# A change to a kernel

A Trainium2 kernel in raw Bass. Each change is traced through the code before it is run; then its result is given, and at the end why.

## The inputs

From the reference program:

~~~python
kernel_name = 'mk_lm_tower_d1_tok_ids1024_r4_3caafe'
~~~

The reference program's inputs, by name, type and shape:

~~~text
x: int32 [128, 128]
L0_tok_weight: float32 [50257, 256]
L0_attn_Wq: float32 [256, 1024]
L0_attn_bq: float32 [1024]
L0_attn_Wk: float32 [256, 1024]
L0_attn_bk: float32 [1024]
L0_attn_Wv: float32 [256, 1024]
L0_attn_bv: float32 [1024]
L0_attn_Wo: float32 [1024, 256]
L0_attn_bo: float32 [256]
L0_ffn_Wq: float32 [256, 256]
L0_ffn_Wk: float32 [256, 256]
L0_ffn_Wv: float32 [256, 256]
L0_ffn_Wo: float32 [256, 256]
L0_ffn_Wff: float32 [256, 256]
~~~

## The kernel

This version passes the check below. Parts that the changes do not touch are left out, as marked.

~~~python
import concourse.bass as bass
from concourse import mybir
from contextlib import ExitStack
F32 = mybir.dt.float32
F16 = mybir.dt.float16
BF16 = mybir.dt.bfloat16
I32 = mybir.dt.int32
ALU = mybir.AluOpType
ACT = mybir.ActivationFunctionType
AX = mybir.AxisListType
STEPS = 8
SPAN = range(-1, 3)
def tower_kernel(nc, tok, table, wq, bq, wk, bk, wv, bv, wo, bo, wq2, wk2, wv2, wo2, wff, out):
    P = 128
    NSEQ = out.shape[0]
    D = table.shape[1]
    DC = D // P
    H = 16
    HD = wq.shape[1] // H
    HC = wq.shape[1] // P
    HALF = P // 2
    T = 4
    NG = NSEQ // T
    N = T * P
    VW = HD + 2
# ... lines 26 to 28 left out
    WIN = 64
    WS = 64.0
# ... lines 31 to 35 left out
    MASKED = -1e30
# ... lines 37 to 65 left out
    for p, (kind, _, n) in enumerate(STEADY):
# ... lines 67 to 79 left out
        same = [x for x in runs[:here] if BANK[x[1], x[3]] == BANK[kind, n]]
        if not same:
            return None
        when, k, dd, m = same[-1]
        return k, dd + now - when, m
    ctx = ExitStack()
    with ctx:
        def sb(name, shape, dt):
            return ctx.enter_context(nc.sbuf_tensor(name, shape, dt))
        def sem(name):
            return ctx.enter_context(nc.semaphore(name))
        w1_hi = sb("w1_hi", [P, 3, DC, H * HD], F16)
        w1_lo = sb("w1_lo", [P, 3, DC, H * HD], F16)
        wo_hi = sb("wo_hi", [P, HC, D], F16)
        wo_lo = sb("wo_lo", [P, HC, D], F16)
        w2_hi = sb("w2_hi", [P, 3, DC, D], F16)
        w2_lo = sb("w2_lo", [P, 3, DC, D], F16)
        wf_hi = sb("wf_hi", [P, DC, 2 * D], F16)
        wf_lo = sb("wf_lo", [P, DC, 2 * D], F16)
        bias_qk = sb("bias_qk", [P, 2, HC], F32)
        bv_col = sb("bv_col", [P, HC], F32)
        c_all = sb("c_all", [P, D], F32)
        ones_row = sb("ones_row", [1, P], F32)
        ident = sb("ident", [P, P], F32)
        ident_b = sb("ident_b", [P, P], BF16)
        band = sb("band", [P, 2, P], BF16)
        ident_h = sb("ident_h", [P, HALF], BF16)
# ... lines 107 to 114 left out
        h3 = sb("h3", [P, T, D], F32)
# ... lines 116 to 120 left out
        xT_hi = sb("xT_hi", [P, 2, DC, N], F16)
        xT_lo = sb("xT_lo", [P, 2, DC, N], F16)
        x2T_hi = sb("x2T_hi", [P, DC, P], F16)
        x2T_lo = sb("x2T_lo", [P, DC, P], F16)
        q_hi = sb("q_hi", [P, HC, N], F16)
        q_lo = sb("q_lo", [P, HC, N], F16)
        k_hi = sb("k_hi", [P, HC, N], F16)
        k_lo = sb("k_lo", [P, HC, N], F16)
        v_hi = sb("v_hi", [P, T, H, VW], F16)
        v_lo = sb("v_lo", [P, T, H, VW], F16)
        neg_max = sb("neg_max", [P, 2, 2, C4], BF16)
        e_f = sb("e_f", [P, 2, 2, C4, P], F32)
# ... lines 133 to 135 left out
        o_f = sb("o_f", [P, 2, 4, HD], F32)
        oT_hi = sb("oT_hi", [P, T, HC, P], F16)
        oT_lo = sb("oT_lo", [P, T, HC, P], F16)
        qk2 = sb("qk2", [P, 2 * (H * HALF + DH2)], F16)
        qk2T = sb("qk2T", [P, 2, 2, H // 2, P], F16)
# ... lines 141 to 145 left out
        v2n = sb("v2n", [P, 2, H, 2, DH2], F32)
        zT_hi = sb("zT_hi", [P, DC, P], F16)
        zT_lo = sb("zT_lo", [P, DC, P], F16)
        z2 = sb("z2", [P, T, D], F32)
        square = sb("square", [P, 2, D], F32)
        ss = sb("ss", [P, 2, T], F32)
        inv = sb("inv", [P, 3, T], F32)
        y = sb("y", [P, T, D], F32)
# ... lines 154 to 166 stand in the diff
            "p w (h c) -> p w h c", c=2 * DH2)[:, :, 0:2 * H - 1:2, 0:DH2]
# ... lines 168 to 178 stand in the diff
        dve_past = sem("dve_past")
        sp_past = sem("sp_past")
        idx_in = sem("idx_in")
        idx2_in = sem("idx2_in")
        gathered = sem("gathered")
# ... lines 184 to 208 left out
        qk2_zero = sem("qk2_zero")
# ... lines 210 to 217 left out
        high = {kind: sem(f"high_{kind}") for kind in ("x2T", "qk2", "k", "q", "v", "o", "z", "xT")}
# ... lines 219 to 230 left out
            return it * per + (n - d * per)
        def iterations(nc_engine, body):
            for it in range(-1, NG + 2):
                body(it, live_in(it))
# ... lines 235 to 259 stand in the diff
                        sp.dma_start(idx2[:], tok[:, bass.ds(it * T, T)]).then_inc(idx2_in, 16)
                    for d, t in at("qk2", s, live):
                        sp.wait_ge(done["qk2"], count(it, T, d, t + 1))
                        sp.sem_inc(sp_past, 1)
                        ge(sp, s2_ps, count(it, W, d, 2 * t - 2))
                        sp.sem_inc(sp_past, 1)
                        sp.dma_start_transpose(qk2T[:, t % 2].rearrange("p w h n -> p (w h) n"),
                                               qk2[:, 0:2 * H * HALF]).then_inc(qk2_in[t % 2], 16)
                    if s == 5 and 2 in live:
                        ge(sp, out_sum, count(it, 1, 2, 1))
                        sp.sem_inc(sp_past, 1)
                        sp.dma_start(out_q[:, bass.ds(it * T - 2 * T, T), :], y[:]).then_inc(stored, 16)
                    if s == 5 and 1 in live:
                        sp.wait_ge(done["wo"], count(it, T, 1, T))
                        sp.sem_inc(sp_past, 1)
                        ge(sp, out_sum, count(it, 1, 1, 0))
                        sp.sem_inc(sp_past, 1)
                        sp.dma_start(h3[:], h2[:]).then_inc(h3_in, 16)
            iterations(nc.sync, iteration)
            sp.wait_ge(stored, 16 * NG)
# ... lines 280 to 313 stand in the diff
                        ef = e_f[:, w % 2].rearrange("p b c n -> p (b c) n")
                        pool.wait_ge(e_exp, count(it, W, d, w + 1))
                        pool.sem_inc(pool_past, 1)
                        nc.gpsimd.affine_select(out=ef, in_=ef, compare_op=ALU.is_ge, fill=0.0, base=0,
                                                pattern=[[0, 2 * C4], [1, P]], channel_multiplier=-1).then_inc(e_msk0, 1)
                        pool.wait_ge(e_msk0, count(it, W, d, w + 1))
                        pool.sem_inc(pool_past, 1)
                        eh = ef[:, :, WIN:P]
                        nc.gpsimd.affine_select(out=eh, in_=eh, compare_op=ALU.is_ge, fill=0.0, base=0,
                                                pattern=[[0, 2 * C4], [-1, P - WIN]], channel_multiplier=1
# ... lines 324 to 326 left out
                        pool.sem_inc(pool_past, 1)
                        nc.gpsimd.tensor_copy(e_hi[:, w % 2].rearrange("p b c n -> p (b c n)"),
                                              e_f[:, w % 2].rearrange("p b c n -> p (b c n)")).then_inc(e_h, 1)
                        pool.wait_ge(e_h, count(it, W, d, w + 1))
                        nc.gpsimd.tensor_tensor(e_lo[:, w % 2].rearrange("p b c n -> p (b c n)"),
                                                e_f[:, w % 2].rearrange("p b c n -> p (b c n)"),
                                                e_hi[:, w % 2].rearrange("p b c n -> p (b c n)"),
                                                ALU.subtract).then_inc(e_l, 1)
                    if s == 0 and -1 in live:
                        pool.wait_ge(idx_in, count(it, 16, -1, 16))
                        ge(pool, xn_ok, count(it, T, -1, 0))
                        pool.sem_inc(pool_past, 1)
                        for t in range(T):
# ... lines 340 to 345 stand in the diff
                        pool.wait_ge(ln1_rs, count(it, 1, -1, 1))
                        for t in range(T):
                            sh = nc.gpsimd.tensor_scalar(shift[:, 0, t:t + 1], mv[:, 0, t, 0:1], rstd[:, 0, t:t + 1],
                                                         -1.0, ALU.mult, ALU.mult)
                        sh.then_inc(ln1_sh, 1)
                    for d, t in at("wo", s, live):
# ... lines 352 to 355 left out
                        nc.gpsimd.tensor_scalar(shift[:, 1, t:t + 1], mv[:, 1, t, 0:1], rstd[:, 1, t:t + 1], -1.0,
                                                ALU.mult, ALU.mult).then_inc(ln2_sh, 1)
                    if s == 3 and 2 in live:
                        pool.wait_ge(ss_ok, count(it, 2 * T, 2, 2 * T))
                        pool.sem_inc(pool_past, 1)
                        nc.gpsimd.tensor_scalar(inv[:, 0], ss[:, 0], (L2_EPS * WS * WS) ** 2, None,
# ... lines 362 to 365 left out
                        nc.gpsimd.tensor_tensor(ss[:, 1], ss[:, 1], inv[:, 0], ALU.mult).then_inc(nrm, 1)
                        pool.wait_ge(nrm, count(it, 7, 2, 3))
                        nc.gpsimd.tensor_tensor(ss[:, 1], ss[:, 1], inv[:, 0], ALU.mult).then_inc(nrm, 1)
                        pool.wait_ge(nrm, count(it, 7, 2, 4))
                        pool.sem_inc(pool_past, 1)
# ... lines 371 to 375 left out
                        nc.gpsimd.tensor_tensor(inv[:, 2], inv[:, 0], inv[:, 1], ALU.mult).then_inc(nrm, 1)
                    if s == 4 and 0 in live:
                        pool.wait_ge(idx2_in, count(it, 16, 0, 16))
                        ge(pool, done["wo"], count(it, T, 0, 0))
                        pool.sem_inc(pool_past, 1)
# ... lines 381 to 384 left out
                    if s == 5 and 2 in live:
                        pool.wait_ge(gelu_ok, count(it, 1, 2, 1))
                        pool.wait_ge(h3_in, count(it, 16, 2, 16))
                        pool.sem_inc(pool_past, 1)
# ... lines 389 to 412 stand in the diff
                if kind == "xT":
                    nc.scalar.activation(xT_hi[:, (it - d) % 2, :, 2 * n * P:2 * (n + 1) * P].rearrange("p c (t n) -> p t c n", t=2),
                                         b.rearrange("p (t c n) -> p t c n", t=2, c=DC),
                                         ACT.Copy).then_inc(high[kind], 1)
                elif kind == "x2T":
                    nc.scalar.activation(x2T_hi[:].rearrange("p c n -> p (c n)"), b[:, 0:D],
                                         ACT.Copy).then_inc(high[kind], 1)
                elif kind == "z":
                    nc.scalar.activation(zT_hi[:].rearrange("p c n -> p (c n)"), b[:, 0:D],
# ... lines 422 to 427 stand in the diff
                    nc.scalar.activation(v_hi[:, t, e * 8:(e + 1) * 8, 0:HD], b.rearrange("p (h d) -> p h d", d=HD),
                                         ACT.Copy).then_inc(high[kind], 1)
                elif kind == "o":
                    e, t = n // T, n % T
                    nc.scalar.activation(oT_hi[:, t, e * C4:(e + 1) * C4].rearrange("p c n -> p (c n)"), b,
                                         ACT.Copy).then_inc(high[kind], 1)
                elif kind == "qk2":
                    if n == 0:
                        act.wait_ge(qk2_zero, 1)
                    ge(act, qk2_in[(n - 1) % 2], 16 * (2 * (it - d) + (n + 1) // 2))
                    nc.scalar.activation(qk2_highs[:, 0], b[:, 0:D].rearrange("p (h c) -> p h c", c=DH2).unsqueeze(
                        2).broadcast_to([P, H, 2, DH2]), ACT.Copy)
                    nc.scalar.activation(qk2_highs[:, 1], b[:, D:2 * D].rearrange("p (h c) -> p h c", c=DH2).unsqueeze(
                        2).broadcast_to([P, H, 2, DH2]), ACT.Copy).then_inc(high[kind], 1)
                elif kind == "v2":
                    ge(act, v2n_ok, count(it, T, d, n - 1))
                    nc.scalar.activation(v2[:, n % 2], b[:, 0:D], ACT.Copy).then_inc(done[kind], 1)
                elif kind == "wf":
                    ge(act, nrm, count(it, 7, d, 0))
                    ge(act, gelu_ok, count(it, 1, d, 0))
                    for e in range(2):
                        nc.scalar.activation(square[:, e], b[:, e * D:(e + 1) * D], ACT.Square,
                                             accum_out=ss[:, e, n:n + 1]).then_inc(ss_ok, 1)
                    nc.scalar.activation(z2[:, n], b[:, D:2 * D], ACT.Copy).then_inc(done[kind], 1)
            def exp2(it, d, v):
# ... lines 453 to 455 left out
                nc.scalar.activation(f[:, t % 2, c].rearrange("p (b m) n -> p b (m n)", b=2), EF[:], ACT.Exp,
                                     scale=SCALE2).then_inc(f_exp, 2)
            def normed(it, d, t):
                act.wait_ge(ln1_sh, count(it, 1, d, 1))
                ge(act, made["xT"], count(it, T // 2, d, 0))
                nc.scalar.activation(xn[:, t], rows[:, t], ACT.Identity, scale=rstd[:, 0, t:t + 1],
                                     bias=shift[:, 0, t:t + 1]).then_inc(xn_ok, 1)
            def iteration(it, live):
                for s in range(STEPS):
                    for d, v in before(s, live, "s2"):
                        exp2(it, d, v)
                    for kind, d, n in jobs(s, live, 0):
                        if kind != "wo":
                            taken(it, kind, d, n)
                    for d, t in before(s, live, "wo"):
                        act.wait_ge(ln2_sh, count(it, T, d, t + 1))
                        ge(act, made["x2T"], count(it, T, d, t - 1))
                        nc.scalar.activation(x2[:, t % 2], h2[:, t], ACT.Identity, scale=rstd[:, 1, t:t + 1],
# ... lines 474 to 477 left out
                    if s == 4 and 2 in live:
# ... lines 479 to 481 left out
                        for t in range(T):
                            ins = nc.scalar.activation(y[:, t], z2[:, t], ACT.Gelu, scale=inv[:, 2, t:t + 1])
                        ins.then_inc(gelu_ok, 1)
                    for d, w in at("sm", s, live):
                        act.wait_ge(st_ps, count(it, W, d, w + 1))
                        ge(act, e_l, count(it, W, d, w - 1))
                        nc.scalar.activation(e_f[:, w % 2].rearrange("p b c n -> p b (c n)"), AB[:], ACT.Exp,
                                             scale=SCALE1).then_inc(e_exp, 1)
                    for kind, d, n in jobs(s, live, 1):
                        if kind != "pv":
                            taken(it, kind, d, n)
# ... lines 493 to 519 stand in the diff
                b = RG[:, BANK[kind, n]]
                if kind in high:
                    dve.wait_ge(high[kind], count(it, PER[kind], d, n + 1))
                else:
                    dve.wait_ge(made[kind], count(it, PER[kind], d, n + 1))
                if kind == "xT":
                    at_n = slice(2 * n * P, 2 * (n + 1) * P)
                    nc.vector.tensor_tensor(xT_lo[:, (it - d) % 2, :, at_n].rearrange("p c (t n) -> p t c n", t=2),
                                            b.rearrange("p (t c n) -> p t c n", t=2, c=DC),
                                            xT_hi[:, (it - d) % 2, :, at_n].rearrange("p c (t n) -> p t c n", t=2),
                                            ALU.subtract).then_inc(done[kind], 1)
                elif kind in ("x2T", "z"):
                    lo, hi = (x2T_lo, x2T_hi) if kind == "x2T" else (zT_lo, zT_hi)
                    nc.vector.tensor_tensor(lo[:].rearrange("p c n -> p (c n)"), b[:, 0:D],
                                            hi[:].rearrange("p c n -> p (c n)"), ALU.subtract).then_inc(done[kind], 1)
                elif kind in ("k", "q"):
                    lo, hi, w = (k_lo, k_hi, 1) if kind == "k" else (q_lo, q_hi, 0)
                    nc.vector.scalar_tensor_tensor(out=lo[:, n], in0=b, scalar=bias_qk[:, w, n:n + 1],
                                                   in1=hi[:, n], op0=ALU.add, op1=ALU.subtract).then_inc(done[kind], 1)
                elif kind == "v":
                    e, t = n // T, n % T
                    hs = slice(e * 8, (e + 1) * 8)
                    nc.vector.tensor_tensor(v_lo[:, t, hs, 0:HD], b.rearrange("p (h d) -> p h d", d=HD),
                                            v_hi[:, t, hs, 0:HD], ALU.subtract).then_inc(done[kind], 1)
                elif kind == "o":
                    e, t = n // T, n % T
                    cs = slice(e * C4, (e + 1) * C4)
                    nc.vector.tensor_tensor(oT_lo[:, t, cs].rearrange("p c n -> p (c n)"), b,
                                            oT_hi[:, t, cs].rearrange("p c n -> p (c n)"),
                                            ALU.subtract).then_inc(done[kind], 1)
                elif kind == "qk2":
                    nc.vector.tensor_tensor(qk2_lows, b.rearrange("p (w h c) -> p w h c", w=2, c=DH2),
                                            qk2_highs[:, :, :, 0], ALU.subtract).then_inc(done[kind], 1)
                elif kind == "pv":
                    if n % 2 == 0:
                        return
                    pv = pair(n // 2)[:, :, 0:4 * VW].rearrange("p b (g d) -> p b g d", d=VW)
                    nc.vector.reciprocal(rsum[:], pv[:, :, :, HD]).then_inc(o_r, 1)
                    dve.wait_ge(o_r, count(it, W, d, n // 2 + 1))
                    nc.vector.tensor_tensor(o_f[:], pv[:, :, :, 0:HD], rsum[:].unsqueeze(3).broadcast_to([P, 2, 4, HD]),
                                            ALU.mult).then_inc(done[kind], 2)
                elif kind == "wo":
# ... lines 562 to 566 left out
                    nc.vector.scalar_tensor_tensor(out=h2[:, n], in0=b[:, 0:D], scalar=UNSCALE, in1=res1[:, n],
                                                   op0=ALU.mult, op1=ALU.add).then_inc(done[kind], 1)
# ... lines 569 to 571 left out
                    dve.sem_inc(dve_past, 1)
                    nc.vector.bn_aggr(mv[:, 1, n], st6[:, 1, n]).then_inc(ln2_mv, 1)
                    dve.wait_ge(ln2_mv, count(it, T, d, n + 1))
                    nc.vector.tensor_scalar(rstd[:, 1, n:n + 1], mv[:, 1, n, 1:2], LN_EPS, None,
                                            ALU.add).then_inc(ln2_eps, 1)
            def first_norm(it):
# ... lines 578 to 582 left out
                dve.sem_inc(dve_past, 1)
# ... lines 584 to 586 left out
                nc.vector.tensor_scalar(rstd[:, 0], mv[:, 0, :, 1], LN_EPS, None, ALU.add).then_inc(ln1_eps, 1)
            def sums(it, d, v):
                t, c = v // 2, v % 2
                dve.wait_ge(f_exp, count(it, 2 * W, d, 2 * v + 2))
                nc.vector.tensor_reduce(out=sum2[:, t % 2, c * 8:(c + 1) * 8], in_=f[:, t % 2, c], op=ALU.add,
# ... lines 592 to 599 left out
                for e in range(2):
                    half = nc.vector.tensor_tensor(
                        v2n[:, t % 2].rearrange("p (c a b) e d -> p c a b e d", c=2, b=2)[:, :, :, e, e],
                        v2[:, t % 2].rearrange("p (c a b d) -> p c a b d", c=2, b=2, d=DH2)[:, :, :, e],
                        rsum2[:, t % 2].rearrange("p (c b a) -> p c b a", c=2, b=2)[:, :, e].unsqueeze(3).broadcast_to(
                            [P, 2, H // 4, DH2]), ALU.mult)
                half.then_inc(v2n_ok, 1)
            def iteration(it, live):
                for s in range(STEPS):
                    for d, w in at("sm", s, live):
                        dve.wait_ge(sm_ps, count(it, W, d, w + 1))
                        ge(dve, st_ps, count(it, W, d, w - 1))
                        nc.vector.tensor_reduce(out=neg_max[:, w % 2], in_=AB[:].rearrange("p b (c n) -> p b c n", c=C4),
                                                op=ALU.max, axis=AX.X, negate=True).then_inc(m_neg, 1)
                    for kind, d, n in jobs(s, live, 0):
                        if kind in ("x2T", "qk2", "k", "xT"):
# ... lines 616 to 618 left out
                    for kind, d, n in jobs(s, live, 0):
                        if kind == "wo":
# ... lines 621 to 623 left out
                    for d, v in at("s2", s, live):
                        dve.wait_ge(s2_ps, count(it, W, d, v + 1))
                        ge(dve, s2_less, count(it, W, d, v - 1))
                        nc.vector.tensor_reduce(out=neg_max2[:, v % 2], in_=EF[:].rearrange("p b (c n) -> p b c n", c=4),
                                                op=ALU.max, axis=AX.X, negate=True).then_inc(m2_ok, 1)
# ... lines 629 to 634 stand in the diff
            MM, TR = nc.tensor.matmul, nc.tensor.transpose
            SPLIT = ((0, 0), (0, 1), (1, 0))
            def product(dst, a, b):
                n = 0
                for (ah, al), (bh, bl) in zip(a, b):
                    for x, w in ((ah, bh), (ah, bl), (al, bh)):
# ... lines 641 to 664 stand in the diff
                return [(hi[:, w, i, at_n], lo[:, w, i, at_n]) for i in range(DC)]
            def job(it, kind, d, n):
                last = before_on_bank(it, kind, d, n)
                if last is not None:
                    ge(pe, done[last[0]], count(it, PER[last[0]], last[1], last[2] + 1))
                b = RG[:, BANK[kind, n]]
                if kind == "xT":
                    pe.wait_ge(xn_ok, count(it, T, d, 2 * n + 2))
                    for a in range(2 * DC):
                        t, c = 2 * n + a // DC, a % DC
                        ins = TR(b[:, a * P:(a + 1) * P], xn[:, t, c * P:(c + 1) * P], ident[:])
# ... lines 676 to 685 stand in the diff
                elif kind == "pv":
                    w, g = n // 2, n % 2
                    e, t = w // T, w % T
                    if g == 0:
                        pe.wait_ge(e_l, count(it, W, d, w + 1))
                        pe.wait_ge(done["v"], count(it, W, d, w + 1))
                    for j in range(4):
                        ex = (slice(None), w % 2, j % 2, 2 * g + j // 2)
                        h = 8 * e + 4 * g + j
                        ins = product(b[:, j * VW:(j + 1) * VW], [(e_hi[ex], e_lo[ex])], [(v_hi[:, t, h], v_lo[:, t, h])])
                elif kind == "o":
                    pe.wait_ge(done["pv"], count(it, 2 * W, d, 2 * n + 2))
                    of = o_f[:].rearrange("p a g d -> p (a g d)")
                    for c in range(C4):
# ... lines 700 to 705 stand in the diff
                    pe.wait_ge(x2_ok, count(it, T, d, n + 1))
                    for c in range(DC):
# ... lines 708 to 713 stand in the diff
                    ins = product(b[:, 0:D], [(x2T_hi[:, i], x2T_lo[:, i]) for i in range(DC)],
                                  weights(w2_hi, w2_lo, 2, slice(0, D)))
                elif kind == "z":
                    pe.wait_ge(v2n_ok, count(it, T, d, n + 1))
                    for c in range(DC):
                        for e in range(2):
                            for a in range(4):
                                ins = MM(b[2 * DH2 * a:2 * DH2 * (a + 1), c * P:(c + 1) * P],
                                         v2n[:, n % 2, 8 * c + 2 * a + e].rearrange("p e d -> p (e d)"),
# ... lines 723 to 728 stand in the diff
            def for_max(it, d, w):
# ... lines 730 to 735 stand in the diff
                        r = slice(b * HALF, (b + 1) * HALF)
                        MM(AB[:, b].rearrange("p (c n) -> p c n", c=C4)[:, :, g * HALF:(g + 1) * HALF], band[r, g],
                           ident_h[r].unsqueeze(1).broadcast_to([HALF, C4, HALF]), start=g == 0, stop=False,
                           skip_group_check=True)
                for i in range(C4):
                    for b in range(2):
                        ins = MM(AB[:, b, i * P:(i + 1) * P], half(q_hi, e * C4 + i, t, b), half(k_hi, e * C4 + i, t, b),
                                 start=False, stop=i == C4 - 1, skip_group_check=True)
                ins.then_inc(sm_ps, 1)
            def add_max(w, i, rows_b, bank, first):
                r = slice(rows_b * HALF, (rows_b + 1) * HALF)
                at_q = slice(i * P + rows_b * HALF, i * P + (rows_b + 1) * HALF)
                return MM(AB[:, bank, at_q], neg_max[r, w % 2, bank, i:i + 1].broadcast_to([HALF, P]), ident_b[r, r],
                          start=first, stop=False, skip_group_check=True)
            def scores(it, d, w, split):
# ... lines 751 to 756 left out
                for i in range(C4):
                    for n, (x, z) in enumerate(((k_hi, q_hi), (k_hi, q_lo), (k_lo, q_hi))):
                        for b in range(2):
                            ins = MM(AB[:, b, i * P:(i + 1) * P], half(x, e * C4 + i, t, b), half(z, e * C4 + i, t, b),
                                     start=not split and i == 0 and n == 0, stop=False, skip_group_check=True)
                            if i == C4 - 1 and n == 2:
                                ins.then_inc(st_part, 1)
            def scores2(it, d, v):
# ... lines 765 to 768 left out
                for m in range(4):
                    for b in range(2):
                        r = slice(b * HALF, (b + 1) * HALF)
                        ins = MM(EF[:, b, m * P:(m + 1) * P], qk2T[r, t % 2, 1, 4 * c + m], qk2T[r, t % 2, 0, 4 * c + m],
                                 start=m == 0, stop=False, skip_group_check=True)
                ins.then_inc(s2_ps, 1)
            def less_max2(it, d, v):
                pe.wait_ge(m2_ok, count(it, W, d, v + 1))
                for b in range(2):
                    ins = MM(EF[:, b], ident_b[:], neg_max2[:, v % 2, b].unsqueeze(2).broadcast_to([P, 4, P]),
                             start=False, stop=True, skip_group_check=True)
                ins.then_inc(s2_less, 1)
            def iteration(it, live):
                for s in range(STEPS):
# ... lines 783 to 791 left out
                    for d, w in first:
                        if second:
                            pe.wait_ge(st_part, count(it, 2 * W, d, 2 * w + 2))
                        for i in range(C4):
                            for b in range(2):
                                if second:
                                    ins = add_max(w, i, b, 1 - b, False)
                                else:
                                    ins = MM(AB[:, b, i * P:(i + 1) * P],
                                             neg_max[:, w % 2, b, i:i + 1].broadcast_to([P, P]), ident_b[:],
                                             start=False, stop=False, skip_group_check=True)
                        ins.then_inc(st_ps, 1)
                    for kind, d, n in jobs(s, live, 1):
# ... lines 805 to 810 stand in the diff
def kernel(**inputs):
    import numpy as _np
    import concourse.bacc as _bacc
# ... lines 814 to 830 left out
~~~

## The check

Each version is built for the chip and then run in the instruction-level simulator with its race detector on. The run must end, and the outputs must be finite and agree with the reference within bounds. A version can fail by a data race, a semaphore race, a deadlock, NaN or inf, wrong values, a read of memory that it has not written, or a refusal by the build. The simulator fills memory that was never written with NaN and refuses most reads of bytes that still belong to an earlier tile.

## Change 1, to the kernel above

~~~diff
--- before.py
+++ after.py
@@ -154,13 +154,13 @@
         c_row, bo_row = rows_1[:, 0], rows_1[:, 1]
         def flat32(x, pattern):
             return x.rearrange(pattern).bitcast(F32)
-        st_w1 = [flat32(x[:], "p c n -> p (c n)").rearrange("p (c n) -> p c n", c=DC) for x in (q_hi, q_lo, k_hi)]
-        st_wo = flat32(k_lo[:], "p c n -> p (c n)").rearrange("p (c n) -> p c n", c=HC)
-        in_hi = flat32(oT_hi[:], "p t c n -> p (t c n)")
-        in_lo = flat32(oT_lo[:], "p t c n -> p (t c n)")
-        st_w2 = [in_hi[:, i * 512:(i + 1) * 512].rearrange("p (c n) -> p c n", c=DC) for i in range(3)]
-        st_wo2 = in_hi[:, 1536:2048].rearrange("p (c n) -> p c n", c=DC)
-        st_wff, wo2T, st_wf = [in_lo[:, i * 512:(i + 1) * 512].rearrange("p (c n) -> p c n", c=DC) for i in range(3)]
+        early = f[:].rearrange("p t c m n -> p (t c m n)")
+        st_w1 = [x.rearrange("p (c n) -> p c n", c=DC) for x in
+                 (early[:, 0:2048], early[:, 2048:4096], e_f[:].rearrange("p w b c n -> p (w b c n)"))]
+        st_wo = flat32(qk2T[:], "p t w h n -> p (t w h n)").rearrange("p (c n) -> p c n", c=HC)
+        st_w2 = [y[:, 0:2], y[:, 2:4], z2[:, 0:2]]
+        st_wo2 = z2[:, 2:4]
+        st_wff, wo2T, st_wf = h3[:, 0:2], h3[:, 2:4], square
         qk2_highs = qk2[:].rearrange("p (w r) -> p w r", w=2)[:, :, 0:H * HALF].rearrange(
             "p w (h c) -> p w h c", c=HALF)[:, :, :, 0:2 * DH2].rearrange("p w h (i c) -> p w h i c", i=2)
         qk2_lows = qk2[:, 2 * DH2:2 * DH2 + 2 * (H * HALF - 2 * DH2)].rearrange("p (w r) -> p w r", w=2).rearrange(
@@ -168,11 +168,31 @@
         AB = ctx.enter_context(nc.psum_tensor("scores1", [P, 2, 512], F32))
         EF = ctx.enter_context(nc.psum_tensor("scores2", [P, 2, 512], F32))
         RG = ctx.enter_context(nc.psum_tensor("ring", [P, 4, 512], F32))
-        w_in = sem("w_in")
-        w_split = sem("w_split")
-        w_tmp = sem("w_tmp")
-        w_ps = sem("w_ps")
-        w_bias = sem("w_bias")
+        w1_in = [sem(f"w1_in{i}") for i in range(3)]
+        wo_in = sem("wo_in")
+        w2_in = sem("w2_in")
+        wo2_in = sem("wo2_in")
+        wff_in = sem("wff_in")
+        bqk_in = sem("bqk_in")
+        bv_in = sem("bv_in")
+        bo_in = sem("bo_in")
+        w1_high = sem("w1_high")
+        w1_ok = sem("w1_ok")
+        wo_high = sem("wo_high")
+        wo_ok = sem("wo_ok")
+        w2_high = sem("w2_high")
+        w2_ok = sem("w2_ok")
+        wf_high = sem("wf_high")
+        wf_ok = sem("wf_ok")
+        wo2T_ps = sem("wo2T_ps")
+        wo2T_ok = sem("wo2T_ok")
+        wf_ps = sem("wf_ps")
+        wf_f = sem("wf_f")
+        bqk_ok = sem("bqk_ok")
+        c_ps = sem("c_ps")
+        c_row_ok = sem("c_row_ok")
+        c_ps2 = sem("c_ps2")
+        c_ok = sem("c_ok")
         consts = sem("consts")
         cstep = sem("cstep")
         pool_past = sem("pool_past")
@@ -235,25 +255,31 @@
         block = ctx.enter_context(nc.Block())
         @block.sync
         def _(sp):
-            for i, w in enumerate((wq, wk, wv)):
-                sp.dma_start(st_w1[i], w.rearrange("(c p) n -> p c n", p=P)).then_inc(w_in, 16)
-            sp.dma_start(st_wo, wo.rearrange("(c p) n -> p c n", p=P)).then_inc(w_in, 16)
-            for i, w in enumerate((wq2, wk2, wv2)):
-                sp.dma_start(st_w2[i], w.rearrange("(c p) n -> p c n", p=P)).then_inc(w_in, 16)
-            sp.dma_start(st_wo2, wo2.rearrange("(c p) n -> p c n", p=P)).then_inc(w_in, 16)
-            sp.dma_start(st_wff, wff.rearrange("(c p) n -> p c n", p=P)).then_inc(w_in, 16)
-            with nc.allow_non_contiguous_dma(reason="biases, once"):
-                for i, b in enumerate((bq, bk)):
-                    sp.dma_start(bias_qk[:, i, :], b.rearrange("(c p) -> p c", p=P)).then_inc(w_in, 16)
-                sp.dma_start(bv_col[:], bv.rearrange("(c p) -> p c", p=P)).then_inc(w_in, 16)
-            sp.dma_start(bo_row[:], bo.rearrange("(a n) -> a n", a=1)).then_inc(w_in, 16)
-            sp.wait_ge(qk2_zero, 1)
+            def load_weights():
+                def w_rows(w):
+                    return w.rearrange("(c p) n -> p c n", p=P)
+                for i, w in ((1, wk), (0, wq)):
+                    sp.dma_start(st_w1[i], w_rows(w)).then_inc(w1_in[i], 16)
+                sp.dma_start(st_wo2, w_rows(wo2)).then_inc(wo2_in, 16)
+                sp.dma_start(st_wff, w_rows(wff)).then_inc(wff_in, 16)
+                sp.dma_start(st_w1[2], w_rows(wv)).then_inc(w1_in[2], 16)
+                with nc.allow_non_contiguous_dma(reason="biases, once"):
+                    for i, b in enumerate((bq, bk)):
+                        sp.dma_start(bias_qk[:, i, :], b.rearrange("(c p) -> p c", p=P)).then_inc(bqk_in, 16)
+                    sp.dma_start(st_wo, w_rows(wo)).then_inc(wo_in, 16)
+                    sp.dma_start(bv_col[:], bv.rearrange("(c p) -> p c", p=P)).then_inc(bv_in, 16)
+                sp.dma_start(bo_row[:], bo.rearrange("(a n) -> a n", a=1)).then_inc(bo_in, 16)
+                for i, w in enumerate((wq2, wk2, wv2)):
+                    sp.dma_start(st_w2[i], w_rows(w)).then_inc(w2_in, 16)
+                sp.wait_ge(qk2_zero, 1)
             def iteration(it, live):
                 for s in range(STEPS):
                     if s == 0 and -1 in live:
                         ge(sp, gathered, count(it, 16 * T, -1, 0))
                         sp.sem_inc(sp_past, 1)
                         sp.dma_start(idx[:], tok[:, bass.ds(it * T + T, T)]).then_inc(idx_in, 16)
+                        if it == -1:
+                            load_weights()
                     if s == 2 and 0 in live:
                         ge(sp, gathered2, count(it, 16 * T, 0, 0))
                         sp.sem_inc(sp_past, 1)
@@ -280,34 +306,36 @@
         @block.gpsimd
         def _(pool):
             nc.gpsimd.memset(ident[:], 0.0).then_inc(cstep, 1)
-            nc.gpsimd.memset(band[:], 0.0).then_inc(cstep, 1)
-            pool.wait_ge(cstep, 2)
+            pool.wait_ge(cstep, 1)
             nc.gpsimd.affine_select(out=ident[:], in_=ident[:], compare_op=ALU.not_equal, fill=1.0, base=0,
                                     pattern=[[-1, P]], channel_multiplier=1).then_inc(cstep, 1)
-            for b in range(2):
-                for g in range(2):
-                    x = band[b * HALF:(b + 1) * HALF, g]
-                    nc.gpsimd.affine_select(out=x, in_=x, compare_op=ALU.is_ge, fill=MASKED, base=-g * HALF,
-                                            pattern=[[1, P]], channel_multiplier=-1).then_inc(cstep, 1)
-                pool.wait_ge(cstep, 5 + 2 * b)
-            for b in range(2):
-                for g in range(2):
-                    x = band[b * HALF:(b + 1) * HALF, g]
-                    nc.gpsimd.affine_select(out=x, in_=x, compare_op=ALU.is_ge, fill=MASKED, base=g * HALF + WIN,
-                                            pattern=[[-1, P]], channel_multiplier=1).then_inc(cstep, 1)
-                pool.wait_ge(cstep, 9 + 2 * b)
-            nc.gpsimd.tensor_copy(ident_h[0:HALF], ident[0:HALF, 0:HALF]).then_inc(cstep, 1)
-            pool.wait_ge(cstep, 12)
-            nc.gpsimd.tensor_copy(ident_h[HALF:P], ident[HALF:P, HALF:P]).then_inc(cstep, 1)
-            pool.wait_ge(cstep, 13)
-            nc.gpsimd.tensor_copy(ident_b[:], ident[:]).then_inc(consts, 1)
             nc.gpsimd.memset(pow_half[:], -0.5).then_inc(consts, 1)
-            nc.gpsimd.memset(ones_row[:], 1.0).then_inc(consts, 1)
-            nc.gpsimd.memset(v2n[:], 0.0).then_inc(consts, 1)
-            nc.gpsimd.memset(v_lo[:, :, :, HD:VW], 0.0).then_inc(consts, 1)
-            nc.gpsimd.memset(v_hi[:, :, :, HD:HD + 1], 1.0).then_inc(consts, 1)
-            nc.gpsimd.memset(v_hi[:, :, :, HD + 1:VW], 0.0).then_inc(consts, 1)
-            nc.gpsimd.memset(qk2[:], 0.0).then_inc(qk2_zero, 1)
+            def other_constants():
+                nc.gpsimd.memset(band[:], 0.0).then_inc(cstep, 1)
+                pool.wait_ge(cstep, 3)
+                for b in range(2):
+                    for g in range(2):
+                        x = band[b * HALF:(b + 1) * HALF, g]
+                        nc.gpsimd.affine_select(out=x, in_=x, compare_op=ALU.is_ge, fill=MASKED, base=-g * HALF,
+                                                pattern=[[1, P]], channel_multiplier=-1).then_inc(cstep, 1)
+                    pool.wait_ge(cstep, 5 + 2 * b)
+                for b in range(2):
+                    for g in range(2):
+                        x = band[b * HALF:(b + 1) * HALF, g]
+                        nc.gpsimd.affine_select(out=x, in_=x, compare_op=ALU.is_ge, fill=MASKED, base=g * HALF + WIN,
+                                                pattern=[[-1, P]], channel_multiplier=1).then_inc(cstep, 1)
+                    pool.wait_ge(cstep, 9 + 2 * b)
+                nc.gpsimd.tensor_copy(ident_h[0:HALF], ident[0:HALF, 0:HALF]).then_inc(cstep, 1)
+                pool.wait_ge(cstep, 12)
+                nc.gpsimd.tensor_copy(ident_h[HALF:P], ident[HALF:P, HALF:P]).then_inc(cstep, 1)
+                pool.wait_ge(cstep, 13)
+                nc.gpsimd.tensor_copy(ident_b[:], ident[:]).then_inc(consts, 1)
+                nc.gpsimd.memset(ones_row[:], 1.0).then_inc(consts, 1)
+                nc.gpsimd.memset(v2n[:], 0.0).then_inc(consts, 1)
+                nc.gpsimd.memset(v_lo[:, :, :, HD:VW], 0.0).then_inc(consts, 1)
+                nc.gpsimd.memset(v_hi[:, :, :, HD:HD + 1], 1.0).then_inc(consts, 1)
+                nc.gpsimd.memset(v_hi[:, :, :, HD + 1:VW], 0.0).then_inc(consts, 1)
+                nc.gpsimd.memset(qk2[:], 0.0).then_inc(qk2_zero, 1)
             def iteration(it, live):
                 for s in range(STEPS):
                     for d, w in before(s, live, "sm"):
@@ -340,6 +368,8 @@
                             nc.gpsimd.indirect_dma_start(
                                 out=rows[:, t, :], out_offset=None, in_=table[:, :],
                                 in_offset=bass.IndirectOffsetOnAxis(ap=idx[:, t:t + 1], axis=0)).then_inc(gathered, 16)
+                        if it == -1:
+                            other_constants()
                     if s == 1 and -1 in live:
                         pool.wait_ge(ln1_eps, count(it, 1, -1, 1))
                         nc.gpsimd.tensor_tensor(rstd[:, 0, :], rstd[:, 0, :], pow_half[:], ALU.pow).then_inc(ln1_rs, 1)
@@ -389,24 +419,36 @@
                         nc.gpsimd.tensor_tensor(y[:], y[:], h3[:], ALU.add).then_inc(out_sum, 1)
                     for d, t in at("res1", s, live):
                         pool.wait_ge(gathered2, count(it, 16 * T, d, 16 * T))
+                        pool.sem_inc(pool_past, 1)
+                        pool.wait_ge(c_ok, 1)
                         nc.gpsimd.tensor_tensor(res1[:, t], res1[:, t], c_all[:], ALU.add).then_inc(res1_ok, 1)
-            pool.wait_ge(w_bias, 5)
             iterations(nc.gpsimd, iteration)
         @block.scalar
         def _(act):
-            act.wait_ge(w_in, 16 * 13)
-            for i in range(3):
-                nc.scalar.activation(w1_hi[:, i], st_w1[i], ACT.Copy, scale=WS).then_inc(w_tmp, 1)
-            nc.scalar.activation(wo_hi[:], st_wo, ACT.Copy, scale=WS).then_inc(w_tmp, 1)
-            for i in range(3):
-                nc.scalar.activation(w2_hi[:, i], st_w2[i], ACT.Copy, scale=WS).then_inc(w_tmp, 1)
-            nc.scalar.activation(wf_hi[:, :, 0:D], st_wo2, ACT.Copy, scale=WS).then_inc(w_tmp, 1)
-            nc.scalar.activation(bias_qk[:], bias_qk[:], ACT.Copy, scale=WS).then_inc(w_bias, 1)
-            act.wait_ge(w_ps, 3)
-            for c in range(DC):
-                nc.scalar.activation(st_wf[:, c], RG[:, c, 0:D], ACT.Copy).then_inc(w_bias, 1)
-            act.wait_ge(w_bias, 3)
-            nc.scalar.activation(wf_hi[:, :, D:2 * D], st_wf, ACT.Copy, scale=WS).then_inc(w_tmp, 1)
+            def highs(n):
+                if n == 0:
+                    for i in (1, 0):
+                        act.wait_ge(w1_in[i], 16)
+                        nc.scalar.activation(w1_hi[:, i], st_w1[i], ACT.Copy, scale=WS).then_inc(w1_high, 1)
+                    act.wait_ge(wo2T_ps, 1)
+                    nc.scalar.activation(wo2T, AB[:, :, 0:D], ACT.Copy).then_inc(wo2T_ok, 1)
+                    act.wait_ge(w1_in[2], 16)
+                    nc.scalar.activation(w1_hi[:, 2], st_w1[2], ACT.Copy, scale=WS).then_inc(w1_high, 1)
+                    act.wait_ge(bqk_in, 32)
+                    nc.scalar.activation(bias_qk[:], bias_qk[:], ACT.Copy, scale=WS).then_inc(bqk_ok, 1)
+                elif n == 1:
+                    act.wait_ge(wo_in, 16)
+                    nc.scalar.activation(wo_hi[:], st_wo, ACT.Copy, scale=WS).then_inc(wo_high, 1)
+                elif n == 2:
+                    act.wait_ge(w2_in, 48)
+                    for i in range(3):
+                        nc.scalar.activation(w2_hi[:, i], st_w2[i], ACT.Copy, scale=WS).then_inc(w2_high, 1)
+                else:
+                    nc.scalar.activation(wf_hi[:, :, 0:D], st_wo2, ACT.Copy, scale=WS).then_inc(wf_high, 1)
+                    act.wait_ge(wf_ps, 1)
+                    nc.scalar.activation(st_wf[:], EF[:, :, 0:D], ACT.Copy).then_inc(wf_f, 1)
+                    act.wait_ge(wf_f, 1)
+                    nc.scalar.activation(wf_hi[:, :, D:2 * D], st_wf[:], ACT.Copy, scale=WS).then_inc(wf_high, 1)
             def taken(it, kind, d, n):
                 act.wait_ge(made[kind], count(it, PER[kind], d, n + 1))
                 b = RG[:, BANK[kind, n]]
@@ -422,6 +464,8 @@
                                          ACT.Copy).then_inc(high[kind], 1)
                 elif kind in ("k", "q"):
                     hi, w = (k_hi, 1) if kind == "k" else (q_hi, 0)
+                    if kind == "k" and n == 0 and it - d == 0:
+                        act.wait_ge(bqk_ok, 1)
                     nc.scalar.activation(hi[:, n], b, ACT.Identity, bias=bias_qk[:, w, n:n + 1]).then_inc(high[kind], 1)
                 elif kind == "v":
                     e, t = n // T, n % T
@@ -493,27 +537,40 @@
                     if s == 2 and -1 in live:
                         normed(it, -1, 2)
                         normed(it, -1, 3)
+                    if it == -1 and s >= 4:
+                        highs(s - 3)
+            highs(0)
             iterations(nc.scalar, iteration)
         @block.vector
         def _(dve):
-            for n, (lo, st, hi) in enumerate(
-                    [(w1_lo[:, i], st_w1[i], w1_hi[:, i]) for i in range(3)] + [(wo_lo[:], st_wo, wo_hi[:])]
-                    + [(w2_lo[:, i], st_w2[i], w2_hi[:, i]) for i in range(3)]
-                    + [(wf_lo[:, :, 0:D], st_wo2, wf_hi[:, :, 0:D])]):
-                dve.wait_ge(w_tmp, n + 1)
-                nc.vector.scalar_tensor_tensor(out=lo, in0=st, scalar=WS, in1=hi, op0=ALU.mult,
-                                               op1=ALU.subtract).then_inc(w_split, 1)
-            dve.wait_ge(w_ps, 1)
-            for c in range(DC):
-                nc.vector.tensor_copy(wo2T[:, c], AB[:, c, 0:D]).then_inc(w_split, 1)
-            dve.wait_ge(w_tmp, 9)
-            nc.vector.scalar_tensor_tensor(out=wf_lo[:, :, D:2 * D], in0=st_wf, scalar=WS, in1=wf_hi[:, :, D:2 * D],
-                                           op0=ALU.mult, op1=ALU.subtract).then_inc(w_split, 7)
-            dve.wait_ge(w_ps, 4)
-            nc.vector.tensor_tensor(c_row[:], EF[0:1, 0, 0:D], bo_row[:], ALU.add).then_inc(w_split, 1)
-            dve.wait_ge(w_ps, 5)
-            nc.vector.tensor_copy(c_all[:], EF[:, 1, 0:D]).then_inc(w_bias, 2)
-            dve.wait_ge(consts, 7)
+            def low(lo, st, hi):
+                return nc.vector.scalar_tensor_tensor(out=lo, in0=st, scalar=WS, in1=hi, op0=ALU.mult, op1=ALU.subtract)
+            def lows(n):
+                if n == 0:
+                    for j, i in enumerate((1, 0)):
+                        dve.wait_ge(w1_high, j + 1)
+                        low(w1_lo[:, i], st_w1[i], w1_hi[:, i]).then_inc(w1_ok, 1)
+                elif n == 1:
+                    dve.wait_ge(w1_high, 3)
+                    low(w1_lo[:, 2], st_w1[2], w1_hi[:, 2]).then_inc(w1_ok, 1)
+                elif n == 2:
+                    dve.wait_ge(wo_high, 1)
+                    low(wo_lo[:], st_wo, wo_hi[:]).then_inc(wo_ok, 1)
+                elif n == 3:
+                    dve.wait_ge(c_ps, 1)
+                    dve.wait_ge(bo_in, 16)
+                    nc.vector.tensor_tensor(c_row[:], AB[0:1, 0, 0:D], bo_row[:], ALU.add).then_inc(c_row_ok, 1)
+                    for i in range(3):
+                        dve.wait_ge(w2_high, i + 1)
+                        low(w2_lo[:, i], st_w2[i], w2_hi[:, i]).then_inc(w2_ok, 1)
+                else:
+                    dve.wait_ge(c_ps2, 1)
+                    nc.vector.tensor_copy(c_all[:], AB[:, 1, 0:D]).then_inc(c_ok, 1)
+                    dve.wait_ge(wf_high, 1)
+                    low(wf_lo[:, :, 0:D], st_wo2, wf_hi[:, :, 0:D]).then_inc(wf_ok, 1)
+                    dve.wait_ge(wf_high, 2)
+                    low(wf_lo[:, :, D:2 * D], st_wf[:], wf_hi[:, :, D:2 * D]).then_inc(wf_ok, 1)
+                    dve.wait_ge(consts, 7)
             def pair(w):
                 return RG[:, BANK["pv", 2 * w]:BANK["pv", 2 * w] + 2]
             def rest(it, kind, d, n):
@@ -629,6 +686,11 @@
                     for kind, d, n in jobs(s, live, 1):
                         if kind != "v2":
                             rest(it, kind, d, n)
+                    if it == -1 and s == 1:
+                        lows(1)
+                    if it == -1 and s >= 4:
+                        lows(s - 2 if s < 7 else 5)
+            lows(0)
             iterations(nc.vector, iteration)
         @block.tensor
         def _(pe):
@@ -641,24 +703,33 @@
                         ins = MM(dst, x, w, start=n == 0, stop=n == 3 * len(a) - 1, skip_group_check=True)
                         n += 1
                 return ins
-            pe.wait_ge(consts, 7)
-            pe.wait_ge(cstep, 13)
-            pe.wait_ge(w_in, 16 * 13)
-            for c in range(DC):
-                for a in range(DC):
-                    ins = TR(AB[:, c, a * P:(a + 1) * P], st_wo2[:, a, c * P:(c + 1) * P], ident[:])
-            ins.then_inc(w_ps, 1)
-            pe.wait_ge(w_split, 8 + DC)
-            for a in range(DC):
-                for c in range(DC):
-                    ins = MM(RG[:, a, 0:D], wo2T[:, c, a * P:(a + 1) * P], st_wff[:, c], start=c == 0, stop=c == DC - 1)
-                ins.then_inc(w_ps, 1)
-            for c in range(HC):
-                ins = MM(EF[0:1, 0, 0:D], bv_col[:, c:c + 1], st_wo[:, c], start=c == 0, stop=c == HC - 1)
-            ins.then_inc(w_ps, 1)
-            pe.wait_ge(w_split, 18)
-            MM(EF[:, 1, 0:D], ones_row[:], c_row[:], start=True, stop=True).then_inc(w_ps, 1)
-            pe.wait_ge(w_bias, 5)
+            def setup(n):
+                if n == 0:
+                    pe.wait_ge(cstep, 2)
+                    pe.wait_ge(wo2_in, 16)
+                    for c in range(DC):
+                        for a in range(DC):
+                            ins = TR(AB[:, c, a * P:(a + 1) * P], st_wo2[:, a, c * P:(c + 1) * P], ident[:])
+                    ins.then_inc(wo2T_ps, 1)
+                    pe.wait_ge(wo2T_ok, 1)
+                    pe.wait_ge(wff_in, 16)
+                    for a in range(DC):
+                        for c in range(DC):
+                            ins = MM(EF[:, a, 0:D], wo2T[:, c, a * P:(a + 1) * P], st_wff[:, c], start=c == 0,
+                                     stop=c == DC - 1)
+                    ins.then_inc(wf_ps, 1)
+                elif n == 1:
+                    pe.wait_ge(wo_in, 16)
+                    pe.wait_ge(bv_in, 16)
+                    for c in range(HC):
+                        ins = MM(AB[0:1, 0, 0:D], bv_col[:, c:c + 1], st_wo[:, c], start=c == 0, stop=c == HC - 1)
+                    ins.then_inc(c_ps, 1)
+                else:
+                    pe.wait_ge(c_row_ok, 1)
+                    pe.wait_ge(consts, 2)
+                    MM(AB[:, 1, 0:D], ones_row[:], c_row[:], start=True, stop=True).then_inc(c_ps2, 1)
+                    pe.wait_ge(cstep, 13)
+                    pe.wait_ge(consts, 7)
             def half(x, c, t, b):
                 return x[b * HALF:(b + 1) * HALF, c, t * P:(t + 1) * P]
             def weights(hi, lo, w, at_n):
@@ -676,10 +747,14 @@
                 elif kind in ("k", "q"):
                     if kind == "k" and n == 0:
                         pe.wait_ge(done["xT"], count(it, T // 2, d, T // 2))
+                    if n == 0 and it - d == 0:
+                        pe.wait_ge(w1_ok, 1 if kind == "k" else 2)
                     ins = product(b, weights(w1_hi, w1_lo, 1 if kind == "k" else 0, slice(n * P, (n + 1) * P)),
                                   [(xT_hi[:, (it - d) % 2, i], xT_lo[:, (it - d) % 2, i]) for i in range(DC)])
                 elif kind == "v":
                     e, t = n // T, n % T
+                    if n == 0 and it - d == 0:
+                        pe.wait_ge(w1_ok, 3)
                     x = [[z[:, (it - d) % 2, i, t * P:(t + 1) * P] for z in (xT_hi, xT_lo)] for i in range(DC)]
                     ins = product(b, x,
                                   weights(w1_hi, w1_lo, 2, slice(e * 512, (e + 1) * 512)))
@@ -700,6 +775,8 @@
                         ins = TR(b[:, c * P:(c + 1) * P], of[:, c * P:(c + 1) * P], ident[:])
                 elif kind == "wo":
                     pe.wait_ge(done["o"], count(it, W, d, T + n + 1))
+                    if n == 0 and it - d == 0:
+                        pe.wait_ge(wo_ok, 1)
                     ins = product(b[:, 0:D], [(oT_hi[:, n, c], oT_lo[:, n, c]) for c in range(HC)],
                                   [(wo_hi[:, c], wo_lo[:, c]) for c in range(HC)])
                 elif kind == "x2T":
@@ -708,6 +785,8 @@
                         ins = TR(b[:, c * P:(c + 1) * P], x2[:, n % 2, c * P:(c + 1) * P], ident[:])
                 elif kind == "qk2":
                     pe.wait_ge(done["x2T"], count(it, T, d, n + 1))
+                    if n == 0 and it - d == 0:
+                        pe.wait_ge(w2_ok, 3)
                     ins = product(b.rearrange("p (w n) -> p w n", w=2), [(x2T_hi[:, i], x2T_lo[:, i]) for i in range(DC)],
                                   [(w2_hi[:, 0:2, i], w2_lo[:, 0:2, i]) for i in range(DC)])
                 elif kind == "v2":
@@ -723,6 +802,8 @@
                                          f[:, n % 2, c, 4 * e + a], start=e == 0, stop=e == 1, skip_group_check=True)
                 else:
                     pe.wait_ge(done["z"], count(it, T, d, n + 1))
+                    if n == 0 and it - d == 0:
+                        pe.wait_ge(wf_ok, 2)
                     ins = product(b, [(zT_hi[:, c], zT_lo[:, c]) for c in range(DC)],
                                   [(wf_hi[:, c], wf_lo[:, c]) for c in range(DC)])
                 ins.then_inc(made[kind], 1)
@@ -730,6 +811,8 @@
                 e, t = w // T, w % T
                 if t == 0:
                     pe.wait_ge(done["q"], count(it, HC, d, (e + 1) * C4))
+                if w == 0 and it - d == 0:
+                    pe.wait_ge(c_ok, 1)
                 ge(pe, e_exp, count(it, W, d, w))
                 for g in range(2):
                     for b in range(2):
@@ -805,6 +888,9 @@
                         job(it, kind, d, n)
                     for d, v in second:
                         less_max2(it, d, v)
+                    if it == -1 and s in (5, 7):
+                        setup((s - 3) // 2)
+            setup(0)
             iterations(nc.tensor, iteration)
 _INS = ['L0_tok_weight', 'L0_attn_Wq', 'L0_attn_bq', 'L0_attn_Wk', 'L0_attn_bk', 'L0_attn_Wv', 'L0_attn_bv',
         'L0_attn_Wo', 'L0_attn_bo', 'L0_ffn_Wq', 'L0_ffn_Wk', 'L0_ffn_Wv', 'L0_ffn_Wo', 'L0_ffn_Wff']
~~~

### Trace

1. Hunks in order.
 - Staging views: `st_w1` moves to `f` and `e_f`, `st_wo` to `qk2T`, `st_w2` to `y` and `z2[:, 0:2]`, `st_wo2` to `z2[:, 2:4]`, `st_wff`/`wo2T` to `h3`, `st_wf` to `square`.
 - Semaphores: `w_in`, `w_split`, `w_tmp`, `w_ps`, `w_bias` become one per weight or stage.
 - SP: loads move into `load_weights()`, called at `it == -1`, s=0.
 - Pool: `ident` and `pow_half` first, the rest in `other_constants()`. `wait_ge(w_bias, 5)` is replaced by `wait_ge(c_ok, 1)` at res1.
 - ACT: `highs(0)`, then `highs(s - 3)` for s>=4 of iteration -1. `bqk_ok` wait before k.
 - DVE: `lows(0)`, `lows(1)` at s=1, `lows(s - 2 if s < 7 else 5)` for s>=4.
 - PE: `setup(0)`, `setup(1)` at s=5, `setup(2)` at s=7. It uses AB and EF, with waits on `w1_ok`, `wo_ok`, `w2_ok`, `wf_ok`, `c_ok` before first uses.

2. Sizes of the staging views. `b.rearrange("p (h d) -> p h d", d=HD)` puts 8 heads in 512 columns, so HD=64, H*HD=1024, HC=8, C4=4. The old slices of 512 as DC by D give D=256, DC=2. `e_f` holds 2*2*4*128 = 2048 floats = DC*1024. `qk2T` is 2*2*8*128 = 4096 fp16 = 2048 fp32 = HC*256. `y[:, 0:2]`, `z2[:, 2:4]`, `h3[:, 0:2]` and `square` are each [P, 2, 256]. The declaration of `f` is left out; the `early[:, 0:4096]` slice cannot be checked further. The shapes seen agree.

3. DMA counts. Each `w1_in[i]` gets one DMA and a wait of 16. `bqk_in` gets two and a wait of 32, `w2_in` three and a wait of 48. These are full totals, so completion order cannot satisfy them early. `wo2_in`, `wff_in`, `wo_in`, `bv_in` and `bo_in` are one each, waited at 16. Closed.

4. Is `ones_row` ready when PE reads it? The `consts` increments are `pow_half` (1), `ident_b` (2), `ones_row` (3), but `setup(2)` waits `consts, 2`, one short. Another path exists: PE has run xT, which waits `xn_ok`. ACT's `normed` waits `ln1_sh`, and Pool issues that at s=1, after `other_constants()` at s=0. By the Trainium skill's GPSIMD reference each Q7 core takes its shares in turn, and an instruction completes only when all cores have. `ones_row` sits on partition 0, so core 0 wrote it before its share of `ln1_sh`. The count is wrong but this chain covers it, provided xT of d=-1 runs before s=7; the placement is in left-out lines. A weak place, not certain.

5. PSUM in setup. `setup(0)` transposes into AB and ACT reads AB into `wo2T` (`wo2T_ok`), which PE awaits before going on. `setup(1)` writes AB bank 0 later; DVE reads it after `c_ps`. `setup(2)` writes AB bank 1 after `c_row_ok`, and DVE copies it after `c_ps2`. `for_max` waits `c_ok` at w=0. Product sums in EF banks 0 and 1 are read by ACT after `wf_ps`. AB closes.

6. ACT trips by hand, iteration -1, STEPS=8. `if it == -1 and s >= 4: highs(s - 3)` gives s=4: n=1 (wo); s=5: n=2 (w2); s=6: n=3 (else); s=7: n=4 (else again). `highs` branches only on 0, 1, 2 and else, so is the else body executed twice? Yes: no early return and no n==4 branch exists. The first pass takes `wf_high` to 2 and `wf_f` to 1; the second takes `wf_high` to 4 and `wf_f` to 2.

7. Second pass in detail. It rewrites `wf_hi[:, :, 0:D]`, then waits `wf_ps, 1` (already met), rewrites `st_wf` (`square`) from EF, and waits `wf_f, 1`. That wait was met by the first pass and no longer orders anything. The next activation reads `st_wf[:]` directly behind its writer. The skill's VectorE page reports a ScalarE accumulator output used by the next op being read stale without a semaphore, so queue order is not enough for a read after write. This is an unordered read after write on every schedule that reaches it.

8. Against DVE. s=4: `lows(2)`, s=5: `lows(3)`, s=6: `lows(4)`, s=7: `lows(5)`. The last two both fall in the else. `lows(4)` reads `wf_hi[:, :, 0:D]` after `wf_high` 1, then `st_wf` and `wf_hi[:, :, D:2 * D]` after `wf_high` 2. Does ACT's second pass wait for any of that? Its waits are `wf_ps` and `wf_f`; neither comes from DVE. Could the s=7 `taken` waits order it? They wait on `made` from PE jobs issued ahead of `setup(2)` at the end of s=7. DVE's `lows(4)` itself first waits `c_ps2`, signalled by `setup(2)`. So those `made` values cannot follow DVE's reads. The ACT writes to `wf_hi` and `square` and the DVE reads of the same bytes are unordered.

9. `lows(5)` waits `wf_high` 1 and 2, not 3 and 4, so it too can read `wf_hi` and `st_wf` while the second ACT pass writes them. That gives a second pair of unordered accesses.

10. Possible deadlock: DVE stands in `lows(4)` at the end of s=6 until PE ends s=7. A PE job at s=7 that needs `done` from a DVE job of s=7 would close a cycle. The ring has 4 banks, but the table `STEADY` and `before_on_bank` are partly left out, so this cannot be settled. `lows(3)` at s=5 needs `c_ps` from PE at the end of s=5, the same step, which is harmless. `lows(1)` at s=1 needs `w1_high` 3 from `highs(0)`, which needs only DMAs and `wo2T_ps`. `setup(0)` needs `cstep` 2 and `wo2_in`. No cycle there.

11. Remaining places. `c_all` is read by Pool after `c_ok`. k, q, v, wo, qk2 and wf wait their `*_ok` counts: k at 1 (index 1 is split first), q at 2, v at 3, qk2 at 3. `bias_qk` is scaled before k through `bqk_ok`; DVE's k rest waits `high["k"]`, which follows it. v2 uses w2 only after qk2. The staging in `f` is last read by `lows(0)` and that in `e_f` by `lows(1)`, ahead of their later producers. These close.

12. Weighing. The duplicated else bodies follow from printed lines alone: `wf_f` no longer guards the second read of `square`, and `wf_hi` and `square` are rewritten while DVE may read them. The values rewritten in `wf_hi` and `square` are equal; there the race detector is what should object. The short `consts` count is a lesser fault of the same kind. The deadlock depends on unprinted placement. The forecast is a data race on `square`/`wf_hi`.

Verdict before the run: it fails with a data race (chance of passing: 22 in 100).

### Result

The version failed with a data race.

~~~text
RaceCondition: Serialization hazard (Pool instruction with Q7 core 4 reading SBUF partitions 64-79 then Pool instruction with Q7 core 0 reading SBUF partitions 64-79): the earlier instruction completes at semaphore $134 >= 64 and engine Pool has only waited for $134 >= 0 when the current instruction issues; two Q7 cores both reading, or both writing, the same 16 SBUF partitions at the same time can corrupt data and hang the Pool engine (seen on trn2 hardware). Make the Pool engine wait for the earlier instruction's completion before it issues the current one.
Earlier instruction:
I-1171 :  PL DMACopy out=[dt.float32@rows_set+768:[[1024, 128], [1, 256]]] in=[dt.float32@in_L0_tok_weight_dram_set:[[256, 50257], [1, 256]], dt.int32@idx_set+3:[[4, 128], [1, 1]], R[Pool_last_index_1169]] queue=qPoolDynamic mode=Copy oob_is_err=True cce_op=AluOpType.bypass single_packet=False ant_dge_precooked=False  update:S[gathered]+=16
Current instruction:
I-1181 :  PL TensorScalarAffineSelect out=[dt.bfloat16@band_set+16384:[[256, 64], [1, 128]]] in=[R[Pool_val_-246811958_1182], dt.bfloat16@band_set+16384:[[256, 64], [1, 128]]] base=0 pattern=[[1, 128]] channel_multiplier=-1 compare_op=AluOpType.is_ge fill_value=nan  update:S[cstep]++1
~~~

## Trying a fix

The message pairs I-1171, the gather of `rows[:, 3]`, with I-1181, the band select at offset 16384 = 64 * 256, so partition 64. Core 4 reads `idx` on partitions 64-79; the select counts cores from partition 64, so core 0 reads them. `gathered` reaches 64 after four gathers; Pool waited for 0. The change moved `other_constants()` behind them. A wait for 16 * T before the selects closes this and later half copies. `pow_half`, also moved ahead, gets a wait for `consts` 1. Steps 4 and 6 to 10 found further faults: `ones_row` is `consts` 3, `highs(4)` and `lows(5)` repeat their else bodies, and `lows(4)` at s=6 awaits `setup(2)` at s=7. Each body should run once, DVE's at s=7.

~~~diff
--- before.py
+++ after.py
@@ -314,4 +314,6 @@
                 nc.gpsimd.memset(band[:], 0.0).then_inc(cstep, 1)
                 pool.wait_ge(cstep, 3)
+                pool.wait_ge(consts, 1)
+                pool.wait_ge(gathered, 16 * T)
                 for b in range(2):
                     for g in range(2):
@@ -538,5 +540,5 @@
                         normed(it, -1, 2)
                         normed(it, -1, 3)
-                    if it == -1 and s >= 4:
+                    if it == -1 and 4 <= s < 7:
                         highs(s - 3)
             highs(0)
@@ -689,6 +691,6 @@
                     if it == -1 and s == 1:
                         lows(1)
-                    if it == -1 and s >= 4:
-                        lows(s - 2 if s < 7 else 5)
+                    if it == -1 and s in (4, 5, 7):
+                        lows(s - 2 if s < 7 else 4)
             lows(0)
             iterations(nc.vector, iteration)
@@ -727,5 +729,5 @@
                 else:
                     pe.wait_ge(c_row_ok, 1)
-                    pe.wait_ge(consts, 2)
+                    pe.wait_ge(consts, 3)
                     MM(AB[:, 1, 0:D], ones_row[:], c_row[:], start=True, stop=True).then_inc(c_ps2, 1)
                     pe.wait_ge(cstep, 13)
~~~

All four gathers finish before any select or copy starts at partition 64, and their inputs need nothing from `other_constants()`, so the wait cannot deadlock. The final weight bodies run once, giving `wf_high` 2 and `wf_ok` 2 as awaited, and DVE meets `c_ps2` in the step in which PE gives it. The remaining risk lies in the left-out schedule and in staging buffers whose later writers are only partly printed. Chance of passing: 72 in 100.

The patched version passed the check.

The pass confirms that the build, the race detector and the values accept all the edits together; none was tested alone, and the patched version was not run on a chip. The `gathered` wait cures the reported overlap. It gives up running the selects, copies and later memsets while the gathers are in flight. The `consts` 1 wait, the count of 3 and the single else bodies are sound by the code, but no message asked for them.

## Why change 1 failed

The rule comes from the message: two Q7 cores both reading, or both writing, the same 16 partitions must be separated by a completion wait. The `cstep` waits order only the constants. In the first kernel the selects and `tensor_copy(ident_h[HALF:P], ...)` ran before any gather and were waited for by `pool.wait_ge(cstep, 13)`, which protected them. A chip is exposed too: the message reports corruption and Pool hangs seen on trn2.

The trace in hindsight. The verdict of a data race was right, but by a wrong cause: step 6's repeated else body decided it, while the reported race is on Pool. No step tested `other_constants()` against the gathers, and step 11's "These close" did not take them up. Recounted, steps 6 to 9 hold: `highs(3)` and `highs(4)` both take the else, as do `lows(4)` and `lows(5)`, and `wf_high` reaches 4. No printed message reports that fault. The patched version lacks it, calling `highs` 1, 2, 3 at s 4, 5, 6 and `lows` 2, 3, 4 at s 4, 5, 7. Step 4's short count is real and is 3 in the patched version. Step 10's deadlock doubt rested on left-out lines and stays open for the failing version.

To carry over. When the order of two Pool instructions, or a wait between them, changes, count the Q7 cores of each; those of a compute operand are counted from its start partition. Where two different cores would both read, or both write, the same 16 partitions, Pool must wait for the earlier instruction's completion before it issues the later one, whichever of the two comes first.
